# A change to a kernel

A Trainium2 kernel in Tile. Each change is traced through the code before it is run; then its result is given, and at the end why.

## The inputs

From the reference program:

~~~python
kernel_name = 'mk_seq_preln_d2_jaxref_r8_1abd85'
~~~

The reference program's inputs, by name, type and shape:

~~~text
L0_attn_z: float32 [2, 1024, 128]
L0_attn_wq: float32 [128, 64]
L0_attn_wk: float32 [128, 64]
L0_attn_wv: float32 [128, 64]
L0_attn_fcq_w: float32 [64, 1024]
L0_attn_fcq_b: float32 [1024]
L0_attn_fck_w: float32 [64, 1024]
L0_attn_fck_b: float32 [1024]
L0_attn_fcv_w: float32 [64, 1024]
L0_attn_fcv_b: float32 [1024]
L0_attn_fco_w: float32 [1024, 128]
L0_attn_fco_b: float32 [128]
L0_ffn_router_w: float32 [8, 128]
L0_ffn_up_proj: float32 [8, 128, 256]
L0_ffn_down_proj: float32 [8, 128, 128]
L1_attn_W_kv_down: float32 [128, 128]
L1_attn_W_k_up: float32 [128, 128]
L1_attn_W_v_up: float32 [128, 128]
L1_attn_W_q: float32 [128, 128]
L1_attn_W_q_rope: float32 [128, 32]
L1_attn_W_k_rope: float32 [128, 32]
L1_attn_W_o: float32 [128, 128]
L1_ffn_Wr1: float32 [128, 32]
L1_ffn_br1: float32 [32]
L1_ffn_Wr2: float32 [32, 8]
L1_ffn_br2: float32 [8]
L1_ffn_Ws1: float32 [128, 512]
L1_ffn_bs1: float32 [512]
L1_ffn_Ws2: float32 [512, 128]
L1_ffn_bs2: float32 [128]
L1_ffn_We1: float32 [8, 128, 512]
L1_ffn_be1: float32 [8, 512]
L1_ffn_We2: float32 [8, 512, 128]
L1_ffn_be2: float32 [8, 128]
~~~

## The kernel

This version passes the check below. Parts that the changes do not touch are left out, as marked.

~~~python
import math
from contextlib import ExitStack
from itertools import chain
import concourse.bass as bass
import concourse.tile as tile
from concourse import mybir
from concourse.bass_types import dram_disjoint_views
from concourse._compat import with_exitstack
from concourse.masks import make_identity
F32 = mybir.dt.float32
I32 = mybir.dt.int32
U32 = mybir.dt.uint32
AF = mybir.ActivationFunctionType
ALU = mybir.AluOpType
AX = mybir.AxisListType
ET = mybir.EngineType
P = 128
C = 128
NB = 2
T = 1024
NT = T // P
QB = 512
NQB = T // QB
TPB = QB // P
EPS = 1e-5
NEG = -1e30
H0, D0 = 16, 64
H1, D1, DR = 16, 8, 32
NE = 8
NI = 4
def sorted_tiles(nt):
    return (2 * nt * 128 - NE) // 128 + NE
NS = sorted_tiles(NT)
AHEAD = 7
UP_AHEAD = 3
def bc(ap, shape):
    return ap.to_broadcast(list(shape))
@with_exitstack
def two_layers(ctx, tc, a, out):
    nc = tc.nc
    const = ctx.enter_context(tc.tile_pool(name="const", bufs=1))
    psum = {}
    def enter_psum(stack, ns, nt, na):
        for k, bufs in (("s", ns), ("t", nt), ("a", na)):
            psum[k] = stack.enter_context(tc.tile_pool(name=f"ps{k}", bufs=bufs, space=bass.MemoryType.PSUM))
    small = ctx.enter_context(tc.tile_pool(name="small", bufs=4))
    def wide():
        return psum["s"].tile([P, 2 * QB], F32, tag="s", name="ps_s")
    def bank():
        return psum["t"].tile([P, QB], F32, tag="t", name="ps_t")
    def acc_bank():
        return psum["a"].tile([P, QB], F32, tag="a", name="ps_a")
    def load(pool, name, shape, src, eng):
        t = pool.tile(list(shape), F32, tag=name, name=name)
        eng.dma_start(out=t if len(src.shape) == 2 else t.rearrange("p (a b) -> p a b", b=src.shape[-1])
                      if len(shape) == 2 else t, in_=src)
        return t
    xs = []
    for b in range(NB):
        xb = const.tile([P, NT, C], F32, tag=f"x{b}", name=f"x{b}")
# ... lines 61 to 64 left out
    ident = const.tile([P, P], F32, tag="ident", name="ident")
    make_identity(nc, ident)
    ones_row = const.tile([1, P], F32, tag="ones_row", name="ones_row")
    nc.vector.memset(ones_row, 1.0)
    eps_col = const.tile([P, 1], F32, tag="eps_col", name="eps_col")
    nc.vector.memset(eps_col, EPS)
    neg_half = const.tile([P, 1], F32, tag="neg_half", name="neg_half")
    nc.vector.memset(neg_half, -0.5)
    late0 = ctx.enter_context(ExitStack())
    f0w = late0.enter_context(tc.tile_pool(name="f0w", bufs=1, side="right"))
    enter_psum(ctx, 2, 3, 1)
    def root(r, v, gap=1):
        n = r.shape[1]
        w, z = [small.tile([P, NT], F32, tag=f"rt{k}", name=f"rt{k}", bufs=1)[:, :n] for k in range(2)]
        nc.vector.tensor_scalar(w, v, EPS, None, ALU.add)
        nc.gpsimd.tensor_tensor(r, w, bc(neg_half, [P, n]), ALU.pow)
        for _ in range(gap):
            yield
        nc.vector.tensor_tensor(z, r, r, ALU.mult)
        nc.vector.tensor_tensor(z, z, w, ALU.mult)
        nc.vector.tensor_scalar(z, z, -0.5, 1.5, ALU.mult, ALU.add)
        nc.vector.tensor_tensor(r, r, z, ALU.mult)
    def shift(mv, rstd):
        nm = small.tile([P, NT], F32, tag="shift", name="shift", bufs=2)[:, :rstd.shape[1]]
        nc.vector.scalar_tensor_tensor(nm, mv[:, :, 0], -1.0, rstd, ALU.mult, ALU.mult)
        return nm
    def layernorm_steps(b, pool, got, bufs=2, tag="lnT", first=False, gap=1):
        xb = xs[b]
        stats = small.tile([P, NT, 6], F32, tag="bnst", name="bnst", bufs=2)
        mv = small.tile([P, NT, 2], F32, tag="bnmv", name="bnmv", bufs=2)
# ... lines 95 to 99 left out
        rstd = small.tile([P, NT], F32, tag="rstd", name="rstd", bufs=2)
        if first:
            nc.scalar.activation(rstd, mv[:, :, 1], AF.Sqrt, bias=eps_col)
            nc.vector.reciprocal(rstd, rstd)
        else:
            yield from root(rstd, mv[:, :, 1], gap)
            nm = shift(mv, rstd)
            yield
        lnT = pool.tile([C, T], F32, tag=tag, name=tag, bufs=bufs)
        got.append(lnT)
        ys = []
        for n in range(NT // 2 + 1):
# ... lines 112 to 116 left out
            if n < NT // 2:
                for t in (2 * n, 2 * n + 1):
                    y = small.tile([P, C], F32, tag="lny", name="lny", bufs=4)
                    if first:
                        nc.vector.tensor_scalar(y, xb[:, t, :], mv[:, t, 0:1], rstd[:, t:t + 1],
                                                ALU.subtract, ALU.mult)
                    else:
                        nc.scalar.activation(y, xb[:, t, :], AF.Identity, bias=nm[:, t:t + 1], scale=rstd[:, t:t + 1])
                    ys.append(y)
                yield
    def picks(lg, nt, softmax_of_top, hots, gates):
        shape = [P, nt, NE]
        rank = rank3[:, :nt, :]
        def t3(tag):
            return small.tile([P, NT, NE], F32, tag=tag, name=tag, bufs=1)[:, :nt, :]
        def t2(tag):
            return small.tile([P, NT, 1], F32, tag=tag, name=tag, bufs=1)[:, :nt, :]
# ... lines 134 to 142 left out
        def pick(values, tag, hot):
            m, r = t2(f"r_m{tag}"), t2(f"r_k{tag}")
            eq = t3("r_eq")
            nc.vector.tensor_reduce(m[:, :, 0], values, AX.X, ALU.max)
            nc.vector.tensor_tensor(eq, values, bc(m, shape), ALU.is_equal)
            nc.vector.tensor_tensor(eq, eq, rank, ALU.mult)
            nc.vector.tensor_reduce(r[:, :, 0], eq, AX.X, ALU.max)
            nc.vector.tensor_tensor(hot, eq, bc(r, shape), ALU.is_equal)
            return m
        m1 = pick(pr, "1", hots[0])
        yield
        rest = t3("r_rest")
        nc.vector.scalar_tensor_tensor(rest, hots[0], -2.0, pr, ALU.mult, ALU.add)
        m2 = pick(rest, "2", hots[1])
        yield
        den = t2("r_den")
        g1, g2 = gates
        if softmax_of_top:
# ... lines 161 to 164 left out
            nc.vector.tensor_tensor(g2, g2, g1, ALU.mult)
        else:
            nc.vector.tensor_tensor(den, m1, m2, ALU.add)
            nc.vector.reciprocal(den, den)
            nc.vector.tensor_tensor(g1, m1, den, ALU.mult)
            nc.vector.tensor_tensor(g2, m2, den, ALU.mult)
    def gates0(b, got):
# ... lines 172 to 174 left out
        lg = small.tile([P, NT, NE], F32, tag="r_lg", name="r_lg", bufs=1)
        nc.vector.tensor_copy(lg, ps[:, :NT * NE].rearrange("p (t e) -> p t e", e=NE))
        yield
        hot1, hot2 = [small.tile([P, NT, NE], F32, tag=f"r_h{k}", name=f"r_h{k}", bufs=1) for k in (1, 2)]
        g1, g2 = [small.tile([P, NT, 1], F32, tag=f"r_g{k}", name=f"r_g{k}", bufs=1) for k in (1, 2)]
        yield from picks(lg, NT, False, [hot1, hot2], [g1, g2])
        shape = [P, NT, NE]
        gate = small.tile(shape, F32, tag="gate0", name="gate0", bufs=NB)
# ... lines 183 to 186 left out
    def route0(b, pool, tag, bufs, got, gap):
        yield from layernorm_steps(b, pool, got, bufs, tag, gap=gap)
        yield
        yield from gates0(b, got)
# ... lines 191 to 219 left out
    def places(hots, got):
# ... lines 221 to 223 left out
        hot = small.tile([P, NT, NE], F32, tag="s_hot", name="s_hot", bufs=1)[:, :nt, :]
        nc.vector.tensor_tensor(hot, hots[:, 0], hots[:, 1], ALU.add)
        below = f1.tile([P, QB], F32, tag="r1", name="below")[:, :P]
# ... lines 227 to 233 left out
        both = small.tile([P, 2, NT, NE], F32, tag="s_pos", name="s_pos", bufs=1)[:, :, :nt, :]
# ... lines 235 to 242 left out
        wide_e = small.tile(square, F32, tag="s_sq", name="s_sq", bufs=1)
        tiles = small.tile([P, NE], F32, tag="s_tl", name="s_tl", bufs=1)
        upto = small.tile([P, 1, NE], F32, tag="s_up", name="s_up", bufs=1)
# ... lines 246 to 249 left out
        base = small.tile([P, 1, NE], F32, tag="s_bs", name="s_bs", bufs=1)
# ... lines 251 to 253 left out
        rows = small.tile([P, 2 * NT], F32, tag="s_rw", name="s_rw", bufs=1)[:, :2 * nt].rearrange("p (k t) -> p k t", k=2)
# ... lines 255 to 257 left out
        ge = small.tile([1, NS, NE], F32, tag="s_ge", name="s_ge", bufs=1)[:, :ns, :]
        ef = small.tile([1, NS], F32, tag="s_ef", name="s_ef", bufs=1)[:, :ns]
        ei = small.tile([1, NS], I32, tag="s_ei", name="s_ei", bufs=2)[:, :ns]
# ... lines 261 to 264 left out
    def tokens_of(rows, gates, got):
# ... lines 266 to 269 left out
        ge = f1.tile([P, QB], F32, tag="r1", name="ge")[:, :n * (ns + 1)].rearrange("p (n s) -> p n s", n=n)
        nc.vector.tensor_tensor(ge, bc(rows.unsqueeze(2), [P, n, ns + 1]),
                                bc(steps128[:, :, :ns + 1], [P, n, ns + 1]), ALU.is_ge)
        low = small.tile([P, 2 * NT], F32, tag="s_lo", name="s_lo", bufs=1)[:, :n]
# ... lines 274 to 276 left out
        tile_hot = a1.tile([P, 2 * QB], F32, tag="hs", name="hot")[:, :2 * n * ns].rearrange("p (n o s) -> p n o s", n=n, o=2)
# ... lines 278 to 284 left out
        place_hot = f1.tile([P, 2 * NT, P], F32, tag="place_hot", name="place_hot")
# ... lines 286 to 290 left out
        at = bank()
# ... lines 292 to 294 left out
        atT = f1.tile([P, QB], F32, tag="r1", name="atT")[:2 * ns, :P]
        nc.scalar.copy(atT, at[:2 * ns, :P])
        yield
        at = bank()
        nc.tensor.transpose(at[:, :2 * ns], atT, ident[:2 * ns, :2 * ns])
        gate = small.tile([P, NS], F32, tag="s_gt", name="s_gt", bufs=NB)[:, :ns]
        nc.scalar.copy(gate, at[:, ns:2 * ns])
        row = at[:, :ns]
        idx = small.tile([P, NS], F32, tag="s_ix", name="s_ix", bufs=2)[:, :ns]
        nc.vector.scalar_tensor_tensor(idx, row, 0.0, nobody[:, :ns], ALU.is_equal, ALU.mult)
        to = small.tile([P, NS], U32, tag="s_to", name="s_to", bufs=NB)[:, :ns]
        nc.vector.scalar_tensor_tensor(to, row, -1.0, idx, ALU.add, ALU.add)
        idx = small.tile([P, NS], F32, tag="s_ix", name="s_ix", bufs=2)[:, :ns]
        nc.vector.tensor_scalar(idx, row, float(T), -float(T), ALU.is_gt, ALU.mult)
        nc.vector.scalar_tensor_tensor(idx, row, -1.0, idx, ALU.add, ALU.add)
        token = small.tile([P, NS], U32, tag="s_id", name="s_id", bufs=NB)[:, :ns]
        nc.vector.tensor_scalar(token, idx, 0.0, None, ALU.max)
        got += [token, to, gate]
    zero = const.tile([P, 1], F32, tag="zero", name="zero")
    nc.gpsimd.memset(zero, 0.0)
    routed0 = {0: [], 1: []}
    with ExitStack() as st:
        w0 = st.enter_context(tc.tile_pool(name="w0", bufs=1))
        a0 = st.enter_context(tc.tile_pool(name="a0", bufs=1))
        dr = st.enter_context(tc.tile_pool(name="dr0", bufs=2, space=bass.MemoryType.DRAM))
        NP = H0 // 2
        wqk = load(w0, "wqk", [C, 2 * D0], a["wqk"], nc.scalar)
        wv = load(w0, "wv", [C, D0], a["wv"], nc.scalar)
        fcqk = w0.tile([P, H0 * D0], F32, tag="fcqk", name="fcqk")
# ... lines 324 to 330 left out
        scaled_bq = w0.tile([P, NP], F32, tag="scaled_bq", name="scaled_bq")
# ... lines 332 to 334 left out
        steps128 = const.tile([P, 1, NS + 1], F32, tag="steps128", name="steps128")
        before = const.tile([P, NE, NE], F32, tag="before", name="before")
        nth = const.tile([1, NS], F32, tag="nth", name="nth")
# ... lines 338 to 345 left out
        def latents(b):
# ... lines 347 to 349 left out
            zqk = a0.tile([P, T], F32, tag="zqk", name="zqk", bufs=2)
            zv = a0.tile([P, NT, D0], F32, tag="zv", name="zv", bufs=2)
# ... lines 352 to 363 left out
        def output_weights():
            fcvT = w0.tile([P, NP, D0], F32, tag="fcvT", name="fcvT")
# ... lines 366 to 379 left out
        def output_bias():
            ps = bank()
            for j in range(NP):
                nc.tensor.matmul(ps[:1, :C], bias["v"][:, j:j + 1], fco[:, j, :],
                                 start=(j == 0), stop=(j == NP - 1))
            row = w0.tile([1, C], F32, tag="obrow", name="obrow")
            nc.vector.tensor_tensor(row, ps[:1, :C], fco_b, ALU.add)
            ps = bank()
            nc.tensor.matmul(ps[:, :C], ones_row, row, start=True, stop=True)
            full = w0.tile([P, C], F32, tag="obias", name="obias")
            nc.vector.tensor_copy(full, ps[:, :C])
            return full
        pairs = {}
        def project_qk(b, pr, n):
            if n == 0:
                qk = a0.tile([P, 2, T], F32, tag="qk", name="qk", bufs=2)
                pairs[b, pr] = qk
            qk = pairs[b, pr]
            z, cols = lat[b][0], slice(n * QB, (n + 1) * QB)
            got = [acc_bank(), bank()]
            for h in range(2):
                rows = slice(h * D0, (h + 1) * D0)
                nc.tensor.matmul(got[h], fcqk[rows, pr * P:(pr + 1) * P], z[rows, cols], start=True, stop=True)
            for h, (scale, add) in enumerate(((1.0 / math.sqrt(D0), scaled_bq), (1.0, bias["k"]))):
                nc.scalar.activation(qk[:, h, cols], got[h], AF.Identity, bias=add[:, pr:pr + 1], scale=scale)
        units = [(b, pr, qt) for b in range(NB) for pr in range(NP) for qt in range(NT)]
        N = len(units)
        probs, probsT, sums, recips, accs, aoTs = {}, {}, {}, {}, {}, {}
        def scores(i):
            b, pr, qt = units[i]
            qk = pairs[b, pr]
            s = [wide(), wide()]
            for n in range(2):
                for h in range(2):
                    rows = slice(h * D0, (h + 1) * D0)
                    nc.tensor.matmul(s[h][:, n * QB:(n + 1) * QB], qk[rows, 0, qt * P:(qt + 1) * P],
                                     qk[rows, 1, n * QB:(n + 1) * QB], start=True, stop=True)
            return s
        def maximum(s):
            nmx = small.tile([P, 1], F32, tag="nmx", name="nmx", bufs=4)
            p = a0.tile([P, T], F32, tag="p", name="p", bufs=4)
            nc.vector.tensor_tensor_reduce(p, s, bc(zero, [P, T]), -1.0, 3e38, ALU.add, ALU.min, nmx)
            return p, nmx
        def exponentials(i, moved):
            b, pr, qt = units[i]
            if qt == 0:
                sums[b, pr] = small.tile([P, 2, NT], F32, tag="ssum0", name="ssum0", bufs=3)
            ssum = sums[b, pr]
            probs[i] = []
            for h, (p, nmx) in enumerate(moved):
                nc.scalar.activation(p, p, AF.Exp, bias=nmx, scale=-1.0, accum_out=ssum[:, h, qt:qt + 1])
                probs[i].append(p)
        def reciprocals(key):
            rs = small.tile([P, 2, NT], F32, tag="rs0", name="rs0", bufs=2)
            nc.vector.reciprocal(rs, sums.pop(key))
            return rs
        def scale(key, rs):
# ... lines 437 to 439 left out
            rows = small.tile([2 * NT, P], F32, tag="rsT0", name="rsT0", bufs=2)
            nc.scalar.copy(rows, ps[:2 * NT, :P])
            r = a0.tile([P, T], F32, tag="recip", name="recip", bufs=2)
            flat = dr.tile([2, T], F32, tag="flat", name="flat")
# ... lines 444 to 448 left out
        def fill(i, h):
            ps = [bank(), bank()]
            for k in range(NT):
                for r in range(2):
                    rows = slice(r * 64, (r + 1) * 64)
                    nc.tensor.transpose(ps[r][:, k * 64:(k + 1) * 64], probs[i][h][rows, k * P:(k + 1) * P],
                                        ident[rows, rows])
            return ps
        def evict(i, h, ps, copy):
            for r in range(2):
                copy(probsT[i][h][:, :, r * 64:(r + 1) * 64], ps[r].rearrange("p (j q) -> p j q", q=64))
        def values(i):
# ... lines 461 to 471 left out
            if qt % TPB == TPB - 1:
                if (pr, qt) == (0, TPB - 1):
                    aoTs[b] = a0.tile([P, NP, T], F32, tag="aoT", name="aoT", bufs=2)
                nb = qt // TPB
                nc.vector.tensor_copy(aoTs[b][:, pr, nb * QB:(nb + 1) * QB], acc)
        def project_out(b, t0, nt, js):
            ps = bank()
            for q in range(nt):
                t = t0 + q
                for j in js:
                    nc.tensor.matmul(ps[:, q * C:(q + 1) * C], aoTs[b][:, j, t * P:(t + 1) * P], wout[:, j, :],
                                     start=(j == js[0]), stop=(j == js[-1]))
            xv = xs[b][:, t0:t0 + nt, :].rearrange("p t c -> p (t c)")
            nc.vector.tensor_tensor(xv, ps[:, :nt * C], xv, ALU.add)
        with tc.manual_schedule(engines={ET.PE, ET.DVE, ET.Activation}):
# ... lines 487 to 491 left out
            wout = w0.tile([P, NP, C], F32, tag="wout", name="wout")
            extra = [latents(1), output_weights()]
            routing = route0(0, f0w, "lnT", 1, routed0[0], 1)
            temp = [lambda: a0.tile([P, T], F32, tag="pT", name="h0", bufs=6)[:, :QB],
                    lambda: a0.tile([P, T], F32, tag="p", name="o0", bufs=4)[:, :QB]]
            experts = experts0(0, routed0[0], temp)
            for i in range(N + 3):
                s = scores(i) if i < N else None
                if 1 <= i <= N:
                    probsT[i - 1] = [a0.tile([P, NT, P], F32, tag="pT", name="pT", bufs=6) for _ in range(2)]
                    evict(i - 1, 0, fill(i - 1, 0), nc.scalar.copy)
                if i < N:
                    exponentials(i, [maximum(s[0]), maximum(s[1])])
                done = units[i - 2][:2] if i >= NT and i % NT == 1 else None
                if done:
                    rs = reciprocals(done)
# ... lines 508 to 512 left out
                if i >= N:
                    if i == N + 1:
                        scale(done, rs)
                        for t0 in (0, TPB):
                            project_out(NB - 1, t0, TPB, range(NP - 1))
                    experts(i < N + 2)
                    continue
                b, pr, qt = units[i]
                after = (b, pr + 1) if pr + 1 < NP else (b + 1, 0)
                if after[0] < NB and qt in (1, 5):
                    project_qk(*after, qt // TPB)
# ... lines 524 to 538 left out
    w1 = ctx.enter_context(tc.tile_pool(name="w1", bufs=1))
    wkv = load(w1, "wkv", [C, C], a["w_kv_down"], nc.sync)
    wqk1 = {}
    for k in "qk":
        w = w1.tile([C, 3, 2, 64], F32, tag=f"w{k}1", name=f"w{k}1")
# ... lines 544 to 551 left out
    wo1 = w1.tile([H1 * D1, 2, C], F32, tag="wo1", name="wo1")
# ... lines 553 to 555 left out
    cosT = w1.tile([P, T], F32, tag="cosT", name="cosT")
    sinT = w1.tile([P, T], F32, tag="sinT", name="sinT")
    hmask = w1.tile([P, 4], F32, tag="hmask", name="hmask")
# ... lines 559 to 566 left out
    cmask = w1.tile([P, T], F32, tag="cmask", name="cmask")
    nc.gpsimd.memset(cmask[:, :T - P], 0.0)
    nc.sync.dma_start(out=cmask[:, T - P:], in_=a["c_causal"])
    a1 = ctx.enter_context(tc.tile_pool(name="a1", bufs=1))
    vx = a1.tile([P, NT, 4, 104], F32, tag="vx", name="vx")
    nc.gpsimd.memset(vx, 0.0)
    qTs, kTs, ckvs, qms = {}, {}, {}, {}
    def prepare(b):
        got = []
        yield from layernorm_steps(b, a1, got, 1, gap=1 if b else 5)
        lnT = got[0]
        def latents():
            ckvs[b] = a1.tile([C, T], F32, tag="ckv", name="ckv")
            for n in range(NQB):
                yield
                cols = slice(n * QB, (n + 1) * QB)
                ps = bank()
                nc.tensor.matmul(ps, wkv, lnT[:, cols], start=True, stop=True)
                nc.scalar.copy(ckvs[b][:, cols], ps)
        def rotated(k, src, scale, keep, bufs):
            w = wqk1[k].rearrange("c m o d -> c m (o d)")
            keep[b] = o = [a1.tile([P, T], F32, tag=f"{k}{g}", name=f"{k}{g}", bufs=bufs) for g in range(2)]
            for n in range(NQB):
                cols = slice(n * QB, (n + 1) * QB)
                rot = a1.tile([P, QB], F32, tag="rot", name="rot", bufs=2)
# ... lines 592 to 598 left out
        def queries():
            yield from rotated("q", lnT, 1.0 / math.sqrt(D1 + DR), qTs, 1)
# ... lines 601 to 606 left out
    def mask_queries(b, qt):
        qm = a1.tile([P, 8, P], F32, tag="qm", name="qm", bufs=2)
        for g in range(2):
            nc.gpsimd.tensor_tensor(qm[:, g * 4:(g + 1) * 4, :],
                                    bc(qTs[b][g][:, qt * P:(qt + 1) * P].unsqueeze(1), [P, 4, P]),
                                    bc(hmask.unsqueeze(2), [P, 4, P]), ALU.mult)
        qms[b, qt] = qm
    def spread_values(b):
        for n in range(NQB):
            ps = bank()
            for q in range(TPB):
                t = n * TPB + q
                nc.tensor.matmul(ps[:, q * P:(q + 1) * P], ckvs[b][:, t * P:(t + 1) * P], wv1,
                                 start=True, stop=True)
            for h in range(4):
                nc.vector.tensor_copy(vx[:, n * TPB:(n + 1) * TPB, :, h * 32:h * 32 + D1],
                                      ps.rearrange("p (t g h d) -> p t g h d", t=TPB, g=4, d=D1)[:, :, :, h, :])
    with tc.manual_schedule(engines={ET.PE, ET.DVE, ET.Activation, ET.Pool}):
        temp[:] = [lambda: a1.tile([P, 2 * T], F32, tag="pT", name="h0", bufs=2)[:, :QB],
                   lambda: a1.tile([P, 2 * T], F32, tag="p", name="o0", bufs=2)[:, :QB]]
        routing = route0(1, a1, "k0", 2, routed0[1], 5)
        while experts():
            for _ in range(2):
                next(routing, None)
        for _ in routing:
            pass
        steps = prepare(0)
        left = 0
        experts = experts0(1, routed0[1], temp)
        experts()
        while experts():
            for _ in range(2):
                left += next(steps, 1) is None
        for _ in steps:
# ... lines 641 to 644 left out
    w2 = ctx.enter_context(tc.tile_pool(name="w2", bufs=1, side="right"))
# ... lines 646 to 650 left out
    bs1h = w2.tile([P, NI], F32, tag="bs1h", name="bs1h")
# ... lines 652 to 657 left out
    f1 = ctx.enter_context(tc.tile_pool(name="f1", bufs=1, side="right"))
    dr1 = ctx.enter_context(tc.tile_pool(name="dr1", bufs=1, space=bass.MemoryType.DRAM))
    normed, results, views = [], [], []
    for b in range(NB):
        normed.append(dr1.tile([T, C], F32, tag="normed", name="normed", bufs=NB))
        results.append(nc.dram_tensor(f"results{b}", (2 * T + NS * P, C), F32).ap())
        views.append(dram_disjoint_views(results[b], NS))
    upper = load(w2, "upper", [P, P], a["c_causal"], nc.gpsimd)
    ones = w2.tile([P, P], F32, tag="ones", name="ones")
    nc.gpsimd.memset(ones, 1.0)
    number = w2.tile([P, 2, NT], F32, tag="number", name="number")
    nc.gpsimd.iota(number, [[T, 2], [P, NT]], base=1, channel_multiplier=1, allow_small_or_imprecise_dtypes=True)
    place = w2.tile([P, P], F32, tag="place", name="place")
    nc.gpsimd.iota(place, [[1, P]], base=0, channel_multiplier=0, allow_small_or_imprecise_dtypes=True)
    nobody = w2.tile([P, NS], F32, tag="nobody", name="nobody")
    nc.gpsimd.iota(nobody, [[P, NS]], base=2 * T + 1, channel_multiplier=1, allow_small_or_imprecise_dtypes=True)
    ys, norms, hots, gains, rows_of, tiles_of = {}, {}, {}, {}, {}, {}
    def route1(b, t0, nt, tag_y, tag_n):
        if t0 == 0:
            y = a1.tile([P, T], F32, tag=tag_y, name="y1", bufs=1 if tag_y == "ckv" else 2)
            ys[b] = y.rearrange("p (t c) -> p t c", c=C)
            norms[b] = a1.tile([C, T], F32, tag=tag_n, name="lnT1", bufs=1 if tag_n == "lnT" else 2)
            gains[b] = small.tile([P, 2, NT], F32, tag="s_g", name="s_g", bufs=NB)
            hots[b] = small.tile([P, 2, NT, NE], F32, tag="s_h", name="s_h", bufs=NB)
        y, lnT = ys[b], norms[b]
        tiles = slice(t0, t0 + nt)
        cols = slice(t0 * P, (t0 + nt) * P)
        n = nt * P
        mv = small.tile([P, NT, 2], F32, tag="bnmv", name="bnmv", bufs=2)
        stats = small.tile([P, NT, 6], F32, tag="bnst", name="bnst", bufs=2)
        for t in range(t0, t0 + nt):
            nc.vector.bn_stats(stats[:, t, :], xs[b][:, t, :])
            nc.vector.bn_aggr(mv[:, t, :], stats[:, t, :])
        yield
        rstd = small.tile([P, NT], F32, tag="rstd", name="rstd", bufs=2)[:, tiles]
        yield from root(rstd, mv[:, tiles, 1], 2 if nt == 1 else 1)
        nm = shift(mv[:, tiles], rstd)
        for q in range(nt):
            nc.scalar.activation(y[:, t0 + q, :], xs[b][:, t0 + q, :], AF.Identity, bias=nm[:, q:q + 1],
                                 scale=rstd[:, q:q + 1])
        yield
        ps = bank()
        for q in range(nt):
            t = t0 + q
            nc.tensor.transpose(ps[:, q * P:(q + 1) * P], y[:, t, :], ident)
        nc.scalar.copy(lnT[:, cols], ps[:, :n])
        if nt > 1:
            nc.sync.dma_start(out=normed[b][t0 * P:(t0 + nt) * P, :].rearrange("(t p) c -> p t c", p=P),
                              in_=y[:, tiles, :])
        nc.gpsimd.tensor_tensor(xs[b][:, tiles, :], xs[b][:, tiles, :], bc(bs2.unsqueeze(1), [P, nt, C]), ALU.add)
        yield
        r1 = f1.tile([P, QB], F32, tag="r1", name="r1")
        nc.vector.memset(r1[32:33, :n], 1.0)
        ps = bank()
        nc.tensor.matmul(ps[:32, :n], wr1, lnT[:, cols], start=True, stop=True)
        nc.vector.tensor_scalar(r1[:32, :n], ps[:32, :n], br1, 0.0, ALU.add, ALU.max)
        yield
        ps = bank()
        for q in range(nt):
            nc.tensor.matmul(ps[:, q * NE:(q + 1) * NE], r1[:33, q * P:(q + 1) * P], wr2, start=True, stop=True)
        logits = small.tile([P, NT, NE], F32, tag="r_lg", name="r_lg", bufs=1)[:, :nt, :]
        nc.vector.tensor_copy(logits, ps[:, :nt * NE].rearrange("p (t e) -> p t e", e=NE))
        yield from picks(logits, nt, True, [hots[b][:, k, tiles, :] for k in range(2)],
                         [gains[b][:, k, tiles].unsqueeze(2) for k in range(2)])
        yield
    def send1(b, nt):
        got = []
        yield from places(hots[b][:, :, :nt], got)
        rows, tiles_of[b] = got
        yield
        got = []
        yield from tokens_of(rows, gains[b][:, :, :nt], got)
        rows_of[b] = got
        yield
    def biased1(ps, bias):
        h = f1.tile([P, NI * P], F32, tag="h1", name="h1", bufs=3)
        nc.vector.tensor_tensor(h.rearrange("p (f t) -> p f t", f=NI), ps.rearrange("p (f t) -> p f t", f=NI),
                                bc(bias.unsqueeze(2), [P, NI, P]), ALU.add)
        th = f1.tile([P, NI * P], F32, tag="th1", name="th1", bufs=1)
        nc.scalar.activation(th, h, AF.Tanh, scale=0.5)
        return h, th
    def hidden1(h, th):
        nc.vector.scalar_tensor_tensor(h, th, 1.0, h, ALU.add, ALU.mult)
        return h
    def expert_weights(e):
        w = f1.tile([C, NI * P], F32, tag="we1", name="we1", bufs=UP_AHEAD + 1)
        nc.sync.dma_start(out=w, in_=a["we1"][bass.ds(e, 1)].rearrange("e c d -> (e c) d"))
        return w
    def experts1(b, nt, early):
# ... lines 747 to 749 left out
        def fetch(s):
            if s < ns:
                got[s] = f1.tile([P, C], F32, tag="back", name="back", bufs=AHEAD + 1)
                nc.gpsimd.indirect_dma_start(
                    out=got[s], out_offset=None, in_=normed[b][:nt * P, :],
                    in_offset=bass.IndirectOffsetOnAxis(ap=token[:, s:s + 1], axis=0))
        def numbers(s0):
            n = min(TPB, ns - s0)
            _, v = nc.values_load_multi_w_load_instructions(
                tiles_of[b][:, s0:s0 + n], engines={ET.SP, ET.PE, ET.DVE}, min_val=0, max_val=NE - 1,
                skip_runtime_bounds_check_because="a count that is limited to NE - 1")
            for s in range(s0, s0 + n):
                vals[s] = v[s - s0]
        def first(s):
            if s < ns:
                if s % TPB == 0:
                    numbers(s)
                up[s] = expert_weights(vals[s])
        for s in range(AHEAD):
            fetch(s)
            if (s + 1) % early == 0:
# ... lines 771 to 773 left out
        for i in range(-1, ns + 3):
            yield
            fetch(i + AHEAD + 1)
            if i >= 3:
                j = i - 3
# ... lines 779 to 792 left out
            if 2 <= i <= ns + 1:
                j = i - 2
                for f in range(NI):
                    nc.tensor.matmul(ps[:, :C], h[j][:, f * P:(f + 1) * P],
                                     we2[:, bass.ds((vals[j] * NI + f) * C, C)],
                                     start=(f == 0), stop=(f == NI - 1))
            for q in range(0 if i < 0 else i + 2, min(i + 3, ns)):
                nc.tensor.transpose(ps[:, (2 + q % 2) * C:(3 + q % 2) * C], got.pop(q), ident)
            if 2 <= i <= ns + 1:
                o[j] = f1.tile([P, C], F32, tag="o1", name="o1", bufs=6)
                nc.vector.scalar_tensor_tensor(o[j], ps[:, :C], 0.5, be2[:, bass.ds(vals[j] * C, C)],
                                               ALU.mult, ALU.add)
            for q in range(0 if i < 0 else i + 2, min(i + 3, ns)):
                xT[q] = f1.tile([C, P], F32, tag="xT1", name="xT1", bufs=3)
                nc.scalar.copy(xT[q], ps[:, (2 + q % 2) * C:(3 + q % 2) * C])
    def all_experts1(b, t):
        gate = small.tile([P, 2, NE], F32, tag="gate1", name="gate1", bufs=1)
# ... lines 810 to 814 left out
        for i in range(NE + 3):
# ... lines 816 to 828 left out
            if 2 <= i <= NE + 1:
# ... lines 830 to 834 left out
                o[e] = f1.tile([P, C], F32, tag="o1", name="o1", bufs=6)
                nc.vector.scalar_tensor_tensor(o[e], ps[:, :C], 0.5, be2[:, e * C:(e + 1) * C], ALU.mult, ALU.add)
            yield
    def store(b, t0, nt):
        rows = slice(t0 * P, (t0 + nt) * P)
        nc.sync.dma_start(out=out[b, rows, :].rearrange("(t p) c -> p t c", p=P), in_=xs[b][:, t0:t0 + nt, :])
    def combine1(b, nt, wait):
        for _ in range(wait):
            yield
        z = a1.tile([P, 2, NT, C], F32, tag="pT", name="z", bufs=2)
        groups = [(t0, min(TPB, nt - t0)) for t0 in range(0, nt, TPB)]
        for t0, n in groups:
            for k in range(2):
                rows = k * T + t0 * P
                nc.sync.dma_start(out=z[:, k, t0:t0 + n], in_=results[b][rows:rows + n * P, :].rearrange("(t p) c -> p t c", p=P))
        for _ in range(4):
            yield
        for t0, n in groups:
            yield
            xv = xs[b][:, t0:t0 + n, :]
            for k in range(2):
                nc.vector.tensor_tensor(xv, z[:, k, t0:t0 + n], xv, ALU.add)
            store(b, t0, n)
    def shared1(b, n):
        cols = slice(n * QB, (n + 1) * QB)
        xv = xs[b][:, n * TPB:(n + 1) * TPB, :].rearrange("p t c -> p (t c)")
        begun = None
        def end():
            h, th = begun
            nc.vector.scalar_tensor_tensor(h, th, 1.0, h, ALU.add, ALU.mult)
        for i2 in range(NI // 2):
            hs = a1.tile([P, 2 * QB], F32, tag="hs", name="hs").rearrange("p (i n) -> p i n", i=2)
            for i in (0, 1):
                if i:
                    end()
                f = 2 * i2 + i
                x, h = bank(), hs[:, i, :]
                nc.tensor.matmul(x, ws1[:, f * P:(f + 1) * P], norms[b][:, cols], start=True, stop=True)
                nc.scalar.activation(h, x, AF.Identity, bias=bs1[:, f:f + 1])
                th = a1.tile([P, QB], F32, tag="rot", name="ths", bufs=2)
                nc.scalar.activation(th, x, AF.Tanh, bias=bs1h[:, f:f + 1], scale=0.5)
                begun = h, th
                yield
            end()
            yield
            ps = bank()
            for q in range(TPB):
                for i in (0, 1):
                    nc.tensor.matmul(ps[:, q * C:(q + 1) * C], hs[:, i, q * P:(q + 1) * P], ws2[:, 2 * i2 + i, :],
                                     start=(i == 0), stop=(i == 1))
            nc.vector.scalar_tensor_tensor(xv, ps, 0.5, xv, ALU.mult, ALU.add)
            yield
    with ExitStack():
        units = [(b, qt, pr) for b in range(NB) for qt in range(NT) for pr in range(8)]
        N = len(units)
        probs, probsT, sums, recips, accs, outs = {}, {}, {}, {}, {}, {}
        def short(i):
            return i < N and units[i][1] < TPB
        def scores(i):
            b, qt, pr = units[i]
            nk = (qt + 1) * P
            if short(i):
                both = wide()
                s = [both[:, h * QB:(h + 1) * QB] for h in range(2)]
            else:
                s = [wide(), wide()]
            for n in range((nk + QB - 1) // QB):
                w = min(QB, nk - n * QB)
                for h in range(2):
                    rows = slice(h * 64, h * 64 + 64)
                    nc.tensor.matmul(s[h][:, n * QB:n * QB + w], qms[b, qt][rows, pr, :],
                                     kTs[b][pr // 4][rows, n * QB:n * QB + w], start=True, stop=True)
            return s
        def maximum(i, s, to):
            nk = (units[i][1] + 1) * P
            nmx = small.tile([P, 1], F32, tag="nmx", name="nmx", bufs=4)
            nc.vector.tensor_tensor_reduce(to[:, :nk], s[:, :nk], cmask[:, T - nk:], -1.0, 3e38,
                                           ALU.add, ALU.min, nmx)
            return nmx
        def maxima(i, s):
            if short(i):
                return s, [maximum(i, s[h], s[h]) for h in range(2)]
            p = a1.tile([P, 2, T], F32, tag="p", name="p", bufs=2)
            return [p[:, h, :] for h in range(2)], [maximum(i, s[h], p[:, h, :]) for h in range(2)], p
        def exponentials(i, s, nmx, p=None):
            b, qt, pr = units[i]
            nk = (qt + 1) * P
            if pr == 0:
                sums[b, qt] = small.tile([P, H1], F32, tag="ssum1", name="ssum1", bufs=2)
            if p is None:
                p = a1.tile([P, 2, T], F32, tag="p", name="p", bufs=2)
            probs[i] = p
            for h in range(2):
                head = pr // 4 * 8 + h * 4 + pr % 4
                nc.scalar.activation(p[:, h, :nk], s[h][:, :nk], AF.Exp, bias=nmx[h], scale=-1.0,
                                     accum_out=sums[b, qt][:, head:head + 1])
        def blocks(i):
            return [(h, j) for h in range(2) for j in range(units[i][1] + 1)]
        def fill(i, f):
            ps = [bank(), bank()]
            for c, (h, j) in enumerate(blocks(i)[8 * f:8 * f + 8]):
                for r in range(2):
                    rows = slice(r * 64, (r + 1) * 64)
                    nc.tensor.transpose(ps[r][:, c * 64:(c + 1) * 64], probs[i][rows, h, j * P:(j + 1) * P],
                                        ident[rows, rows])
            return ps
        def evict(i, f, r, ps, copy):
            n = min(8, len(blocks(i)) - 8 * f)
            copy(probsT[i][:, 8 * f:8 * f + n, r * 64:(r + 1) * 64],
                 ps[r][:, :n * 64].rearrange("p (j q) -> p j q", q=64))
        def reciprocals(key):
            full = small.tile([P, H1 + H1 // 2, D1], F32, tag="rsw1", name="rsw1", bufs=1)
            total = sums.pop(key)
            nc.vector.reciprocal(full[:, :H1, :], bc(total.unsqueeze(2), [P, H1, D1]))
            nc.vector.reciprocal(full[:, H1:, :], bc(total[:, :H1 // 2].unsqueeze(2), [P, H1 // 2, D1]))
            return full.rearrange("p h d -> p (h d)")
        def spread(key, full):
            ps = bank()
            for k in range(2):
                nc.tensor.matmul(ps[:, k * P:(k + 1) * P], full[:, k * 64:k * 64 + P], ident, start=True, stop=True)
            r = small.tile([P, 2 * P], F32, tag="recip1", name="recip1", bufs=1)
            nc.scalar.copy(r, ps[:, :2 * P])
            recips[key] = r
        def values(i):
            b, qt, pr = units[i]
            if pr == 0:
                accs[b, qt] = acc_bank()
            acc = accs[b, qt]
            for j in range(qt + 1):
                for h in range(2):
                    g = pr // 4 * 2 + h
                    k = j % 2
                    to = (g + 2 * k) % 4
                    nc.tensor.matmul(acc[to * 32:(to + 1) * 32, k * P:(k + 1) * P],
                                     vx[:, j, g, pr % 4 * 24:pr % 4 * 24 + 32], probsT[i][:, h * (qt + 1) + j, :],
                                     start=(pr % 4 == 0 and j < 2), stop=(pr % 4 == 3 and j + 2 > qt))
            del probsT[i]
            if pr == 7:
                n = min(2, qt + 1) * P
                aoT = small.tile([H1 * D1, 2 * P], F32, tag="ao1", name="ao1", bufs=1)
                nc.vector.tensor_tensor(aoT[:, :n], acc[:, :n], recips.pop((b, qt))[:, :n], ALU.mult)
                outs[b, qt] = aoT
        def project_out(b, qt):
            ps = bank()
            aoT = outs.pop((b, qt))
            for k in range(min(2, qt + 1)):
                nc.tensor.matmul(ps[:, :C], aoT[:, k * P:(k + 1) * P], wo1[:, k, :], start=(k == 0),
                                 stop=(k == min(1, qt)))
            xv = xs[b][:, qt, :]
            nc.vector.tensor_tensor(xv, ps[:, :C], xv, ALU.add)
        with tc.manual_schedule(engines={ET.PE, ET.DVE, ET.Activation, ET.Pool}):
            steps = prepare(1)
            experts = experts1(0, NT, AHEAD)
            last = N // 2 + 8 * (NT - 1) + 3
            side = [(N // 2 + 3, route1(0, 0, TPB, "ckv", "lnT")), (0, route1(0, TPB, TPB, "ckv", "lnT")),
                    (0, send1(0, NT)), (0, shared1(0, 0)), (0, shared1(0, 1)),
                    (N // 2 + 8 * TPB + 3, route1(1, 0, TPB, "k0", "k1")),
                    (last, route1(1, TPB, 3, "k0", "k1")), (0, send1(1, NT - 1))]
            def work(i):
                while side and i >= side[0][0] and next(side[0][1], N) is not None:
                    side.pop(0)
            issued, ended = {}, None
            def issue(i):
                s = scores(i)
                issued[i] = maxima(i, s)
            for i in range(N + 3):
                ends = units[i - 1][:2] if 1 <= i <= N and units[i - 1][2] == 7 else None
                ahead = short(i) and short(i + 1)
                if i < N and i not in issued:
                    if ahead:
                        issue(i)
                    else:
                        s = scores(i)
                if ahead:
                    issue(i + 1)
                if ended:
                    spread(*ended)
                ended = None
                if 1 <= i <= N:
                    probsT[i - 1] = a1.tile([P, 2 * NT, P], F32, tag="pT", name="pT", bufs=2)
                    ps = fill(i - 1, 0)
                    if not short(i - 1):
                        for r in range(2):
                            evict(i - 1, 0, r, ps, nc.scalar.copy)
                if i < N:
                    if i in issued:
                        exponentials(i, *issued.pop(i))
                    else:
                        exponentials(i, *maxima(i, s))
                if 1 <= i <= N and short(i - 1):
                    evict(i - 1, 0, 0, ps, nc.vector.tensor_copy)
                    evict(i - 1, 0, 1, ps, nc.scalar.copy)
                if ends:
                    ended = ends, reciprocals(ends)
                if i >= last:
                    work(i)
                if 2 <= i <= N + 1:
                    values(i - 2)
                    if units[i - 2] == (0, NT - 1, 7):
                        spread_values(1)
                if 1 <= i <= N and not short(i - 1):
                    ps = fill(i - 1, 1)
                    for r in range(2):
                        evict(i - 1, 1, r, ps, nc.vector.tensor_copy)
                probs.pop(i - 1, None)
                if i >= 3 and units[i - 3][2] == 7:
                    project_out(*units[i - 3][:2])
                work(i)
                if i >= N // 2 + 8 * TPB and i % 2:
                    next(experts, None)
                if i < N:
                    b, qt, pr = units[i]
                    if b == 0 and qt >= 2 and (i % 2 or qt >= NT - 2) and (left > 6 or (qt, pr) >= (NT - 2, 3)):
                        next(steps, None)
                        left -= 1
                    if (b, qt, pr) == (0, NT - 1, 4):
                        for _ in steps:
                            pass
                    if qt + 1 < NT and pr == 0:
                        mask_queries(b, qt + 1)
                    elif b + 1 < NB and (qt, pr) == (NT - 1, 5):
                        mask_queries(b + 1, 0)
            def run(*steps):
                return any([next(g, N) is None for g in steps])
            half, rest = shared1(1, 0), chain(route1(1, NT - 1, 1, "k0", "k1"), shared1(1, 1))
            while side:
                work(N)
                run(experts) or run(half)
                run(rest)
            after = experts1(1, NT - 1, 1)
            for _ in range(AHEAD):
                run(after)
                run(experts) or run(half) or run(rest)
            while run(experts):
                run(after)
            combining = combine1(0, NT, 6)
            while run(after):
                run(half) or run(rest)
                run(combining)
            while run(half) or run(rest):
                pass
            dense, combining = all_experts1(1, NT - 1), combine1(1, NT - 1, 0)
            while run(combining, dense):
                pass
            store(1, NT - 1, 1)
def _arrays(i):
    import numpy as np
    def row(v):
        return np.asarray(v).reshape(1, -1)
    def rotary(w):
        w = np.asarray(w)
        return [w, w[:, DR // 2:], w[:, :DR // 2]]
    def heads_and_rotary(w, r):
        w = np.asarray(w)
        return np.stack([np.concatenate([w[:, g * 64:(g + 1) * 64], *rotary(r)], 1) for g in range(2)])
    a0 = {k: np.asarray(i[f"L0_attn_{k}"]) for k in
          ("z", "wq", "wk", "wv", "fcq_w", "fcq_b", "fck_w", "fck_b", "fcv_w", "fcv_b", "fco_w", "fco_b")}
    f1 = {k: np.asarray(i[f"L1_ffn_{k}"]) for k in
          ("Wr1", "br1", "Wr2", "br2", "Ws1", "bs1", "Ws2", "bs2", "We1", "be1", "We2", "be2")}
    a = {
        "x": a0["z"], "wqk": np.concatenate([a0["wq"], a0["wk"]], 1), "wv": a0["wv"],
        "fco_w": a0["fco_w"], "fco_b": row(a0["fco_b"]),
        "router_w": np.asarray(i["L0_ffn_router_w"]).T,
        "up_proj": i["L0_ffn_up_proj"], "down_proj": i["L0_ffn_down_proj"],
        "w_kv_down": i["L1_attn_W_kv_down"], "w_v_up": i["L1_attn_W_v_up"], "w_o": i["L1_attn_W_o"],
        "wk1": heads_and_rotary(i["L1_attn_W_k_up"], i["L1_attn_W_k_rope"]),
        "wq1": heads_and_rotary(i["L1_attn_W_q"], i["L1_attn_W_q_rope"]),
        "wr1": f1["Wr1"], "br1": f1["br1"].reshape(-1, 1),
        "wr2": np.concatenate([f1["Wr2"], row(f1["br2"])], 0),
        "ws1": f1["Ws1"], "bs1": f1["bs1"].reshape(NI, P).T, "ws2": f1["Ws2"], "bs2": f1["bs2"].reshape(-1, 1),
        "we1": f1["We1"], "be1": f1["be1"].reshape(NE, NI, P).transpose(2, 0, 1),
        "we2": f1["We2"], "be2": f1["be2"],
    }
    for k in "qkv":
        a[f"fc{k}"] = np.concatenate([a0[f"fc{k}_w"], row(a0[f"fc{k}_b"])], 0)
    f = np.float32
    inv_freq = (f(1.0) / f(10000.0) ** (np.arange(0, DR, 2, dtype=f) / f(DR))).astype(f)
    angle = np.outer(np.arange(T, dtype=f), inv_freq).astype(f).T
    cos, sin = np.cos(angle), np.sin(angle)
    a["c_rope"] = np.concatenate([cos, cos, -sin, sin], 0).astype(f)
    hmask = np.zeros((64 + DR, 8), f)
    for h in range(8):
        hmask[h * D1:(h + 1) * D1, h] = 1.0
    hmask[64:] = 1.0
    a["c_hmask"] = hmask
    a["c_causal"] = np.triu(np.full((P, P), NEG, f), 1)
    a["c_rank"] = np.broadcast_to(np.arange(NE, 0, -1).astype(f), (P, NT, NE))
    return {k: np.ascontiguousarray(v) for k, v in a.items()}
def kernel(**inputs):
    import concourse.bacc as bacc
    from concourse.bass_utils import run_bass_kernel_spmd
    nc = bacc.Bacc("TRN2", target_bir_lowering=False, num_devices=1)
    arrays = _arrays(inputs)
    aps = {k: nc.dram_tensor(f"in_{k}", v.shape, mybir.dt.from_np(v.dtype), kind="ExternalInput").ap()
           for k, v in arrays.items()}
    out = nc.dram_tensor("out_x", (NB, T, C), F32, kind="ExternalOutput").ap()
    with tile.TileContext(nc) as tc:
        two_layers(tc, aps, out)
    r = run_bass_kernel_spmd(nc, [{f"in_{k}": v for k, v in arrays.items()}], core_ids=[0])
    return r.results[0]["out_x"]
~~~

## The check

Each version is built for the chip and then run in the instruction-level simulator with its race detector on. The run must end, and the outputs must be finite and agree with the reference within bounds. A version can fail by a data race, a semaphore race, a deadlock, NaN or inf, wrong values, a read of memory that it has not written, or a refusal by the build. The simulator fills memory that was never written with NaN and refuses most reads of bytes that still belong to an earlier tile. Tile gives a tile its slot at its first write; tiles of one tag take their slots in the order in which the code first writes them, while other ready work may be reordered; a deadlock over slots is found when the kernel is built.

## Change 1, to the kernel above

~~~diff
--- before.py
+++ after.py
@@ -1057,14 +1057,17 @@
             def run(*steps):
                 return any([next(g, N) is None for g in steps])
             half, rest = shared1(1, 0), chain(route1(1, NT - 1, 1, "k0", "k1"), shared1(1, 1))
+            k = 0
             while side:
                 work(N)
-                run(experts) or run(half)
+                if k % 2 == 0:
+                    run(experts)
                 run(rest)
+                k += 1
             after = experts1(1, NT - 1, 1)
-            for _ in range(AHEAD):
+            for k in range(AHEAD):
                 run(after)
-                run(experts) or run(half) or run(rest)
+                run(half) if k % 2 else run(experts)
             while run(experts):
                 run(after)
             combining = combine1(0, NT, 6)
~~~

### Trace

1. Hunks in order.
 - `k = 0` and `k += 1`: a counter in `two_layers`.
 - Side loop: `run(experts) or run(half)` becomes `run(experts)` on even `k` only. Tags: `back`, `we1`, `xT1`, `h1`, `th1`, `o1`; `half` no longer runs here (`hs`, `rot`).
 - AHEAD loop: `run(half) if k % 2 else run(experts)`. `rest` is dropped from it.

2. Does rebinding `k` disturb a closure? `enter_psum`, `rotated`, `fetch` and `route1` bind their own `k` or use none, so the printed readers never see this one. Closed.

3. Does everything still finish? `while run(experts): run(after)` drains `experts`, `while run(after)` drains `after`, and `while run(half) or run(rest): pass` finishes the others before `all_experts1(1, NT - 1)`. `combine1(0, NT, 6)` is still created after the `experts` drain. No consumer moves ahead of its producer.

4. Tag `hs` has one slot, shared by `half`, `rest` and the `hot` tile of `tokens_of`. Two open `shared1` generators would block each other on ACT. The side loop now leaves `half` unstarted, so `send1(1, ...)` has `hs` free of it. The AHEAD loop runs `half` at k = 1, 3, 5, and `rest` resumes only after `run(half)` returns False. `rest` is advanced in the side loop exactly as often as before, so its position is unchanged. Its `route1` part needs `r1`, whose order against `send1` is also unchanged.

5. How far behind is `experts`? ns = 2040 // 128 + 8 = 23. The main loop calls it at i = 97, 99, ..., 129: 17 calls. With one prologue yield (lines 771 to 773 of `experts1` are left out), call n executes body i = n - 4, so call 17 is body 13. The last fetch is `fetch(i + AHEAD + 1)` with i = 14: call 18. The first side iteration has k = 0 and makes that call, if the loop runs at all. Let x be the side trips (yields of `places` and `tokens_of` are partly left out) and c = ceil(x/2). At the AHEAD loop, `experts` stands at body 13 + c.

6. Tag `back`, eight slots. After body 13 + c, 7 - c expert tiles await transpose. At AHEAD trip k the new fetch makes k + 1 tiles for `after`, and ceil(k/2) expert bodies have run: the sum is 8 - c + floor(k/2). For k = 6 and c = 1 that is 10, so Pool would wait for up to two later transposes. Is there a cycle? Those transposes read tiles already fetched, ahead in Pool order. If scatters of `o1` wait behind Pool (lines 779 to 792 are left out), six `o1` slots cover the few outputs outstanding. `half` issues no Pool work in its printed body, and `rest` is absent there. A delay only.

7. Overlap in the drain loop. After AHEAD, `experts` is at body 17 + c. Drain trip n runs expert body 17 + c + n, then `after` call 7 + n. Its call 9 (n = 2) is body -1, writing two `xT1` tiles after expert body 19 + c. With c = 2, only tile 22 of `xT1` can be held, and three slots suffice. With c = 1, tiles 21 and 22 are held; the second new write waits on ACT for expert matmul 21 on PE, which comes next and does not need that copy.

8. Tag `h1`, three slots. Assuming one `h` per body, a0 is written after expert body 20 + c. With c = 2, bodies 22 and 23 leave at most two expert tiles beside a0. With c = 1, a1 waits for down matmul 21 in body 23. That matmul needs `hidden1` of 21 already issued; the placement is in left-out lines, so no failure is established. `th1` has one slot: tanh of one stream waits for the DVE `hidden1` of the other, which is issued ahead of anything on DVE needing that tanh.

9. Tag `we1`, four slots: `after` loads its first weights around drain trip 1. Any expert load still to come finds a slot as earlier expert matmuls finish. PSUM banks from `bank()` in `half` are read within the step that fills them, plus the closing add. No long-held bank is added.

10. Data order: tile 7's `route1` reads and writes `xs[1][:, 7]`, while `half` adds to tiles 0 to 3. Arithmetic per element keeps its operands, and Tile supplies the waits for reordered tile accesses.

11. Weighing: the riskiest new access is the `h1`/`xT1` slot sharing between the slower `experts` and `after`. It is closed by the drain offset of 20 + c bodies, firmly for c of 2 or more and probably for c = 1. A slot deadlock is the residual fault; the forecast is a pass.

Verdict before the run: it passes the check (chance of passing: 77 in 100).

### Result

The version passed the check. It also gave the right result on a Trainium2 chip.

## Why change 1 passed

A near version deadlocked:

~~~text
DeadlockException: Deadlock detected!
Tile hs_18421 (needed by I-18424, InstActivation from kernel.py::873) is waiting for a slot of tag 'hs' (without tag= or offset=, a tile's tag is its name) of pool 'a1' (bufs=1); all of that tag's slots are held by hot_18408.
Tile ps_t_18458 (needed by I-18459, InstMatmult from kernel.py::796) is waiting for a slot of tag 't' of pool 'pst' (bufs=3); all of that tag's slots are held by ps_t_18422, ps_t_18433, ps_t_18447.
[cut]
~~~

From that version to this one:

~~~diff
--- before.py
+++ after.py
@@ -1061,13 +1061,12 @@
             while side:
                 work(N)
-                run(half) or run(experts)
-                if k % 2:
+                if k % 2 == 0:
                     run(experts)
                 run(rest)
                 k += 1
             after = experts1(1, NT - 1, 1)
-            for _ in range(AHEAD):
+            for k in range(AHEAD):
                 run(after)
-                run(experts) or run(half) or run(rest)
+                run(half) if k % 2 else run(experts)
             while run(experts):
                 run(after)
~~~

The place most likely to break is tag `hs`: pool `a1` has `bufs=1`, and the tag serves both `shared1` and the `hot` tile of `tokens_of`. In this version the side loop calls only `work(N)`, `experts` and `rest`. `rest` also ends in a `shared1`, but the loop advances it once per trip, exactly as the kernel that passed did. `half` first runs in the AHEAD loop, after `while side:` has ended, so `send1(1, NT - 1)` is finished and every instruction that uses `hot` is already issued.

The near version had `run(half) or run(experts)` inside that loop, so `half` started while `send1` was suspended between yields. Its message shows the result: I-18424, an activation needing `hs_18421`, waits for `hot_18408`. ACT is under manual schedule, so its later work stays behind that activation. Likely `ps_t_18422` is the bank it reads, and the other two held banks wait for work stuck behind it, on ACT or on an engine that waits for ACT (`biased1` reads its bank on DVE). The matmul I-18459 then finds all three `pst` slots held, likely stopping PE before the work that would free `hot`. Lines 292 to 294 are left out, so that last link is not printed.

The rule, from the code and the message: a one-slot tag must not be requested on an in-order engine ahead of work its holder needs for release. Before the change, `run(experts) or run(half)` kept `half` back while `experts` still yielded.

The trace in hindsight. Step 4 decided it: "leaves `half` unstarted, so `send1(1, ...)` has `hs` free of it". The counts hold: ns = 23, 17 calls, last fetch at body 14, 10 `back` tiles for k = 6 and c = 1. Step 11 looked for the main risk in `h1`/`xT1`, while the near version broke at `hs`. Steps 7, 8 and 9 lean on left-out lines of `experts1` (where `xT1` is read, where `hidden1` is called, when early weights load); step 5 assumes one prologue yield and leaves x open. The pass settles for this build that slots of `back`, `xT1`, `h1` and `we1` do not deadlock at the c that this build has; it says nothing of other values of c.

To carry over. When a change moves generator calls between loops under a manual schedule, list the single-slot tags that two generators share, and check that one cannot request the slot while the other is suspended with its releasing work unissued.
